# Two layers: gated delta-rule attention, then causal attention with routed experts

A Trainium2 kernel in raw Bass, and a series of changes to it. Each change is traced through the code, then its result is given.

The kernel writes one instruction queue per engine, and every order between engines comes from a `then_inc` on one queue and a `wait_ge` on another. The first layer runs over NN = 32 groups, four batch pairs times eight groups of two heads, with projections and products on TensorE, copies and table functions on ScalarE, and convolution taps, masks and subtractions on VectorE. Key and query lengths are summed by `ksel` into rows of `bank[7]` and read by `lengths1` once per pair. The triangular inverse of each group starts from 16-wide diagonal blocks in `YP` and `XP`, and the `inv_` functions join them to 32, 64 and 128 through `bank[4]`, `bank[5]` and `PP`. The second layer's attention and expert steps reuse the same eight PSUM banks and much of the same SBUF.

## The inputs

The reference program's inputs, by name, type and shape:

~~~text
L0_attn_x: float32 [8, 256, 128]
L0_attn_Wq: float32 [1024, 128]
L0_attn_Wk: float32 [1024, 128]
L0_attn_Wv: float32 [2048, 128]
L0_attn_Wb: float32 [16, 128]
L0_attn_Wa: float32 [16, 128]
L0_attn_A_log: float32 [16]
L0_attn_dt_bias: float32 [16]
L0_attn_Wo: float32 [128, 2048]
L0_attn_conv_q: float32 [1024, 4]
L0_attn_conv_k: float32 [1024, 4]
L0_attn_conv_v: float32 [2048, 4]
L0_ffn_weight: float32 [128, 128]
L1_attn_wq: float32 [128, 128]
L1_attn_wk: float32 [32, 128]
L1_attn_wv: float32 [32, 128]
L1_attn_wo: float32 [128, 128]
L1_ffn_Wr: float32 [8, 128]
L1_ffn_Wg: float32 [8, 512, 128]
L1_ffn_Wu: float32 [8, 512, 128]
L1_ffn_Wd: float32 [8, 128, 512]
~~~

## The kernel

This version passes the check below. Parts that the changes do not touch are left out, as marked.

~~~python
import concourse.bass as bass
from concourse import mybir
from contextlib import ExitStack
import struct
F32 = mybir.dt.float32
BF16 = mybir.dt.bfloat16
ALU = mybir.AluOpType
ACT = mybir.ActivationFunctionType
AX = mybir.AxisListType
NB, T, D = 8, 256, 128
H, DK, DV = 16, 64, 128
NE, DFF = 8, 512
NP = NB // 2
NT = 16
GH = 2
NG = H // GH
NJ = GH * 4
NN = NP * NG
RK = 10
LAG = 9
def flat(a):
    names = "abcde"[:len(a.shape) - 1]
    return a.rearrange("p " + " ".join(names) + " -> p (" + " ".join(names) + ")")
def program(nc, x_d, wqkv_d, conv_d, wab_d, gate_d, wo_d, sgn_d, awq_d, awk_d, awv_d, awo_d,
            wr_d, wg_d, wu_d, wd_d, acst_d, ident_d, bmask_d, emask_d, lmask_d, sel_d, reset_d, tri_d, amask_d, out_d):
    with ExitStack() as ctx:
        def sb(name, shape, dt=F32):
            return ctx.enter_context(nc.sbuf_tensor(name, shape, dt))
        def sem(name):
            return ctx.enter_context(nc.semaphore(name))
        bank = [ctx.enter_context(nc.psum_tensor(f"bank{i}", [128, 512], F32)) for i in range(8)]
        X = sb("X", [128, NT, 128])
        ident = sb("ident", [128, 128])
        identb = sb("identb", [128, 128], BF16)
        emask = sb("emask", [128, 256])
        emaskb = sb("emaskb", [128, 2, 128], BF16)
        lmask = sb("lmask", [128, 2, 64])
        sel = sb("sel", [128, 78])
        wab = sb("wab", [128, 96])
        cst = sb("cst", [128, 1])
        nh = sb("nh", [128, 8])
        conv = sb("conv", [128, 32, 4])
        acst = sb("acst", [128, 5])
        WQ = sb("WQ", [128, 6144])
        wqkv = WQ[:, 0:4096]
        wo = WQ[:, 4096:6144].rearrange("p (h d) -> p h d", h=H)
        SM = sb("SM", [128, 6405])
        gB, gE = SM[32:48, 0:512], SM[32:48, 512:1024]
        gx, gl, gc, gn, reset = (SM[0:80, o:o + 512] for o in (3072, 3584, 4096, 4608, 5120))
        spl = SM[0:80, 5632:6400].bitcast(BF16).rearrange("p (k t) -> p k t", k=3)
        gate = SM[0:80, 6400:6405]
        CRt = SM[0:6, 0:1024].bitcast(BF16).rearrange("p (s h t) -> p s h t", s=2, h=GH)
        DRt = SM[0:6, 1024:3072].bitcast(BF16).rearrange("p (s h b k t) -> p s h b k t", s=2, h=GH, b=2, k=2)
        KQ = sb("KQ", [128, RK, 2, 2, 256])
        AMt = sb("AM", [128, 3, GH, 2, 768])
        YF = sb("YF", [128, NJ, 128])
        YP = sb("YP", [128, NJ, 64])
        XP = sb("XP", [128, NJ, 64])
        SU = sb("SU", [128, 1056])
# ... lines 60 to 63 left out
        bmask = sb("bmask", [128, 64])
        idle = sb("idle", [128, 512], BF16)
        ones = sb("ones", [128, 32])
        ST = sb("ST", [128, 8, 32])
        scratch = nc.dram_tensor("scratch", (4, 12, 32, 32), F32, kind="Internal").ap()
        PP = sb("PP", [128, NJ, 64])
        Vt = sb("V", [128, 4, GH, 4, 128])
        U = sb("U", [128, GH, 4, 128])
# ... lines 72 to 80 left out
        RR = sb("RR", [128, 2, 4, GH])
        KQf = flat(KQ[:, :, :, :, :])
        wg = KQf[:, 0:4096].rearrange("p (e f) -> p e f", e=NE)
        wu = KQf[:, 4096:8192].rearrange("p (e f) -> p e f", e=NE)
# ... lines 85 to 93 left out
        wd = WQ[:, 0:4096].rearrange("p (e f d) -> p e f d", e=NE, f=4)
        AMf = flat(AMt[:, :, :, :, :])
        HB = [AMf[:, 4096 + i * 512:4608 + i * 512] for i in range(8)]
        Vf, YFf, kyf, vyf = flat(Vt[:, :, :, :, :]), flat(YF[:, :, :]), flat(ky[:, :, :, :]), flat(vy[:, :, :, :])
        PT = [[AMf[:, i * 512:(i + 1) * 512] for i in range(8)], [Vf[:, i * 512:(i + 1) * 512] for i in range(8)]]
        MXP = [SM[:, o:o + 1024].bitcast(BF16).rearrange("p (c x m n) -> p c x m n", c=2, x=2, m=4) for o in (0, 1024)]
        QT = [SM[:, o:o + 1024].bitcast(BF16).rearrange("p (x m t) -> p x m t", x=2, m=4) for o in (2048, 3072)]
        KT = [SM[:, o:o + 256].bitcast(BF16).rearrange("p (x t) -> p x t", x=2) for o in (4096, 4352)]
        VZ = [SM[:, o:o + 256].rearrange("p (c g d) -> p c g d", c=2, g=4) for o in (4608, 4864)]
        kb = [SM[:, 5120:5632], SU[:, 0:512]]
        MXf = [SM[:, o:o + 32] for o in (5632, 5664)]
        MX = [m.rearrange("p (c x m g) -> p c x m g", c=2, x=2, m=4) for m in MXf]
        CT = [flat(U[:, :, :, :]).rearrange("p (c n) -> p c n", c=2), AMf[:, 8192:9216].rearrange("p (c n) -> p c n", c=2)]
        RC = [flat(YP[:, :, :]), YFf[:, 0:512]]
        ab = [[kc[:, i, :] for i in range(2)], [kyf[:, i * 512:i * 512 + 512] for i in range(2)]]
        yb = [[vc[:, i, :] for i in range(2)], [vyf[:, i * 512:i * 512 + 512] for i in range(2)]]
        RG = [et[:, 0, :], et[:, 1, :], qb[:, 0, :], qb[:, 1, :]]
        CMP = flat(XP[:, :, :])[:, 0:256].rearrange("p (t a b) -> p t a b", t=4, a=8)
        CM2 = flat(XP[:, :, :])[:, 256:512].rearrange("p (t a b) -> p t a b", t=4, a=8)
        LG = sb("LG", [128, 4, 8])
        SC = sb("SC", [128, 4, 8])
        S1 = sb("S1", [128, 4])
        CB = sb("CB", [128, 2, 4, 8])
# ... lines 117 to 144 left out
        def ct_of(t):
            return (1 - t % 2) * 8 + (t // 2) % 8
        def squares_of(t):
            return (et, vc)[t // 2 % 2][:, t % 2, :] if t < NK0 else kc[:, t % 2, :]
        def ky_of(t):
            return (ky, vy)[t // 2 % 2 if t < NK0 else 0][:, t % 2]
        def kc_of(t):
            return (kc, qb)[t // 2 % 2 if t < NK0 else 0][:, t % 2, :]
        def kbank(t):
            return bank[t % 2 if t < NK0 else 3 - t % 2]
        def vbank(v):
            return bank[2 * (v % 2)]
        def wbank(n, hh):
            return bank[1 if hh and n < NN - 3 else 4]
        def wide(b):
            return b[:, :].rearrange("p (j n) -> p j n", j=NJ)
        def mask(lv, q):
            return lmask[q, lv:lv + 1, :].to_broadcast([q.stop - q.start, NJ, 64])
        def N4(n):
            return AMt[:, n % 3].rearrange("p h b (c n) -> p (h b) c n", c=3)
        def OT(n):
            return Vt[:, n % 4].rearrange("p h t n -> p h (t n)")
        ALL = slice(0, 128)
        NORMS = [(a, p, 4 * p, 4, xT[:, p % 3, :]) for a, p in
# ... lines 169 to 174 left out
        NI = {(a, i): k for k, (a, i, _, _, _) in enumerate(NORMS)}
        GAP = {}
# ... lines 177 to 185 left out
        def gap(s, kind):
            k, v = GAP[s] if s in GAP else (None, None)
            return v if k == kind else None
        GROUPS = [(g, c) for g in range(4) for c in range(2)]
        BSTEPS = [(0, g, 0) for g in range(4)] + [(1, g, m0) for g in range(4) for m0 in (0, 2)]
        STEPS = [("norm", 0), ("kv", 0)] + [("q", r) for r in range(4)] + [("max", k) for k in range(12)]
        STEPS += [("turn", k) for k in range(4)] + [("exp", a) for a in range(6)] + [("sum", 0), ("exp", 6), ("pv", 0)]
        STEPS += [("exp", a) for a in range(7, 12)] + [("sum", 1), ("pv", 1), ("fin", 0)]
        DSTEPS = [(0, g, 0) for g in range(4)] + [(1, g, t) for g in range(4) for t in range(2)]
        SH, NA = 8, 40
        ITEMS = {}
# ... lines 197 to 199 left out
        NIT = max(ITEMS) + 1
        NORM_AT = {NA * q + 33: ("at", q + 1) for q in range(NP - 1)}
        NORM_EX = {NA * (p + 1) + 10: ("ex", p) for p in range(NP)}
        MORE = {NN + LAG: (0, 8), NN + LAG + 1: (8, 10), NN + LAG + 2: (18, 8)}
        DRAIN = 26
        def step(it, ch):
            q, i = (it - SH * ch) // NA, (it - SH * ch) % NA
            return (q,) + STEPS[i] if 0 <= q < NP and i < len(STEPS) else (0, "none", 0)
# ... lines 208 to 219 left out
        def bank5(j):
            return bank[5] if j > 1 else bank[3]
        def bankP(q, ch):
            return bank[6 + ch] if q or ch else bank[2]
        def read5(use):
            if use[0] in ("at", "ex"):
                return s_nxT, NI[use] + 1
            if use[0] == "router":
                return s_rd, 11 * use[1] + 1
            return s_b5, len([u for u in USE5[:USE5.index(use) + 1] if u[0] in ("kv", "sum", "fin")])
        def free5(use):
            i = USE5.index(use)
            return read5(USE5[i - 1]) if i else (s_am, 6 * NN)
        NS_SET = 9
        ONES = struct.unpack("f", struct.pack("I", 0x3F803F80))[0]
        NSU = 29
# ... lines 236 to 238 left out
        def _(e):
# ... lines 240 to 244 left out
            e.dma_start(gate[:, 0:3], gate_d).then_inc(l_gate, 16)
            e.dma_start(sel[:, :], sel_d).then_inc(l_sel, 16)
            e.dma_start(emask[:, :], emask_d).then_inc(l_em, 16)
            e.dma_start(bmask[:, :], bmask_d).then_inc(l_idp, 16)
# ... lines 249 to 253 left out
            e.wait_ge(s_zero, 4)
            def rows(n):
                p, g, sl = n // NG, n % NG, n % 2
                hs = [slice(32 * k + g * GH, 32 * k + g * GH + GH) for k in range(3)]
# ... lines 258 to 279 left out
            def weights():
                e.wait_ge(s_gk, 3 * (NN - 2))
                for dst, src in ((flat(awq), awq_d), (flat(awk), awk_d), (awv, awv_d), (wr, wr_d), (flat(tri), tri_d), (amask, amask_d),
                                 (flat(awo), awo_d)):
                    e.dma_start(dst, src).then_inc(l_aw, 16)
            def rows_first():
# ... lines 286 to 295 left out
            for n in range(NN):
                blocks(n)
                if n + 1 < NN: rows(n + 1)
                if n == NN - 3: weights()
            e.wait_ge(s_gk, 3 * NN)
# ... lines 301 to 311 left out
        def _(e):
            def norm(key, b, free, value):
                i = NI[key]
                _, _, _, w, _ = NORMS[i]
                e.wait_ge(s_nxn, i + 1)
                if i != 1:
                    e.wait_ge(free, value)
                if i:
                    e.wait_ge(s_nxT, i)
                for k in range(w):
                    ins = e.transpose(b[:, k * 128:(k + 1) * 128], xn[:, k, :], ident[:, :])
                ins.then_inc(s_ntr, 1)
            def gap_wait(s):
                p = gap(s, "gates")
                if p is not None:
                    e.wait_ge(s_gd, 7 * p + 2)
                key = gap(s, "norm")
                if key is not None:
                    e.wait_ge(s_nxT, NI[key] + 1)
                p = gap(s, "signed")
                if p is not None:
                    e.wait_ge(s_sgx, p + 1)
            def kproj(t):
                p, g = t // 16, t // 2 - LAG - 1
                if t % 16 == 0:
                    e.wait_ge(s_nxT, NI["l0", p] + 1)
                if t >= NK0:
                    if t % 2:
                        e.wait_ge(s_vtap, 2 * g + 2)
                    else:
                        e.wait_ge(s_am, 6 * g + 5)
                elif t >= 2:
                    e.wait_ge(s_ktap, t - 1)
                ct = ct_of(t)
                e.matmul(kbank(t)[:, :], wqkv[:, ct * 128:(ct + 1) * 128], xT[:, p % 3, :],
                         start=True, stop=True).then_inc(s_kproj, 1)
            def ksel(t):
                i8, kq, p = (t // 2) % 8, t % 2, t // 16
                rows, o = (bank[7][64:80, :], 16) if kq else (bank[7][0:64, :], 64)
                if p and i8 == 0:
                    e.wait_ge(s_gn, p)
                e.wait_ge(s_ksq, t + 1)
                e.matmul(rows, sel[:, 14 - 2 * i8:14 - 2 * i8 + o], squares_of(t), start=i8 == 0, stop=i8 == 7).then_inc(s_ksel, 1)
            def gates(p):
                if p:
                    e.wait_ge(s_vV, 2 * (NG * p + 2 - LAG))
                b = bank[0 if p else 2]
                e.matmul(b[0:80, :], wab[:, 0:80], xT[:, p % 3, :], start=True, stop=True).then_inc(s_gab, 1)
                e.matmul(b[96:112, :], wab[:, 80:96], xT[:, p % 3, :], start=True, stop=True).then_inc(s_gab, 1)
            def vproj(v):
                n, hh = v // 2, v % 2
                ct = 16 + v % 16
                if hh:
                    e.wait_ge(s_exp, 6 * n + 6)
                else:
                    if n:
                        e.wait_ge(s_vV, v)
                    else:
# ... lines 370 to 383 left out
            def spans(i):
                return [(i, 0, 0, 512)] if i < 2 else [(0, 128, 0, 256), (1, 128, 256, 256)]
            def decay(n, i, hh):
                q, sl = 6 * n + 2 * i + hh, n % 2
                CR, DR = CRt[:, sl], DRt[:, sl]
# ... lines 389 to 395 left out
                for k, (b, s0, o, w) in enumerate(spans(i)):
                    e3 = bank[2][:, o:o + w].rearrange("p (k t) -> p k t", k=2)
                    e.matmul(e3, CR[0:6, hh, b * 256 + s0:b * 256 + s0 + 128], DR[0:6, hh, b, :, s0:256],
                             start=k == 0, stop=False, skip_group_check=True)
                    ins = e.matmul(e3[:, :, 0:128], identb[:, :], emaskb[:, :, :], start=False, stop=True,
                                   skip_group_check=True)
                ins.then_inc(s_ge, 1)
            def gram(n, i):
# ... lines 404 to 408 left out
                        e.wait_ge(s_x, 8 * (n - 3))
                if n or i:
                    e.wait_ge(s_am, 6 * n + 2 * i)
                for b, s0, o, w in spans(i):
                    for hh in range(GH):
                        hp = 64 * hh
                        k3 = bank[(3, 1)[hh]][:, o:o + w].rearrange("p (k t) -> p k t", k=2)
                        ins = e.matmul(k3, KQ[hp:hp + 64, m, b, 0, s0:s0 + 128], KQ[hp:hp + 64, m, b, :, s0:256],
                                       start=True, stop=True)
                ins.then_inc(s_gk, 1)
            def block_of(n, j, q, a):
                return N4(n)[64 * q:64 * q + 64, j // 2, j % 2, a:a + 64]
            def fill(k):
                for _ in range(k):
                    e.matmul(bank[7][96:128, :], identb[:, 0:32], idle[:, :], start=True, stop=True)
            def inv_a(n, lv):
                if lv == 0 and n >= 2:
                    e.wait_ge(s_x, 8 * (n - 2) + (4 if n < NN - 1 else 8))
                elif lv == 0 and n:
                    e.wait_ge(s_in, n)
                elif lv:
                    e.wait_ge(s_ip, 2 * n + 1)
                e.wait_ge(s_ix, 2 * n + lv + 1)
                for j in range(NJ):
                    for q in range(2):
                        pq = slice(64 * q, 64 * q + 64)
                        ins = e.matmul(bank[4][pq, j * 64:j * 64 + 64], block_of(n, j, q, 64 * q), XP[pq, j, :],
                                       start=True, stop=True)
                ins.then_inc(s_ia, 1)
            def inv_b(n, lv):
                if n and lv == 0:
                    e.wait_ge(s_yfo, n)
                e.wait_ge(s_ip, 2 * n + lv + 1)
                for j in range(NJ):
                    for q in range(2):
                        pq = slice(64 * q, 64 * q + 64)
                        ins = e.matmul(bank[5][pq, j * 64:j * 64 + 64], PP[pq, j, :], YP[pq, j, :], start=True, stop=True)
                if lv == 1:
                    for j in range(NJ):
                        ins = e.matmul(bank[4][0:64, j * 64:j * 64 + 64], YP[0:64, j, :], PP[0:64, j, :],
                                       start=True, stop=True)
                ins.then_inc(s_ib, 1)
            def inv_c(n):
                e.wait_ge(s_id, n + 1)
                for j in range(NJ):
                    ins = e.matmul(bank[4][64:128, j * 64:j * 64 + 64], block_of(n, j, 0, 64), XP[0:64, j, :],
                                   start=True, stop=True)
                ins.then_inc(s_ic, 1)
            def inv_d(n):
                e.wait_ge(s_in, n + 1)
                for j in range(NJ):
                    ins = e.matmul(bank[5][0:64, j * 64:j * 64 + 64], PP[64:128, j, :], YP[64:128, j, :],
                                   start=True, stop=True)
                ins.then_inc(s_yfd, 1)
            def solve1(n):
                V = Vt[:, n % 4]
# ... lines 465 to 473 left out
            def solve2(n):
                AM = AMt[:, n % 3]
                e.wait_ge(s_u1, n + 1)
                for k in range(2 * GH):
                    ins = e.matmul(bank[6][:, k * 128:(k + 1) * 128], AM[:, k // 2, k % 2, 128:256],
                                   U[:, k // 2, 2 * (k % 2), :], start=True, stop=True)
                ins.then_inc(s_v2p, 1)
            def solve3(n):
                V = Vt[:, n % 4]
                e.wait_ge(s_v2, n + 1)
                for k in range(2 * GH):
                    ins = e.matmul(bank[6][:, k * 128:(k + 1) * 128], YF[:, 2 * k + 1, :], V[:, k // 2, 2 * (k % 2) + 1, :],
                                   start=True, stop=True)
                ins.then_inc(s_u2p, 1)
            def out(n, hh):
                AM = AMt[:, n % 3]
# ... lines 490 to 500 left out
            def squares(n):
                e.wait_ge(s_ot, 2 * n + 2)
                qv = flat(qb[:, :, :]).rearrange("p (x a i) -> p x a i", a=4, i=32)
                for a in range(4):
                    ins = e.matmul(bank[6][32 * a:32 * a + 32, 0:256].rearrange("p (x i) -> p x i", i=32), ones[:, :], qv[:, :, a, :],
# ... lines 506 to 532 left out
            norm(("l0", 0), bank[0], l_x, 16)
            e.wait_ge(l_wq, 16)
            for t in range(NK0):
                kproj(t)
                if t == 1:
                    e.wait_ge(l_wab, 16)
                    gates(0)
                    e.wait_ge(l_sel, 16)
                if t >= 4 and t % 2 == 0:
                    ksel(t - 4)
                    ksel(t - 3)
                if t == 13:
                    norm(("l0", 1), bank[5], s_nxn, 2)
                if t == 2:
                    e.wait_ge(s_set, NS_SET - 1)
                if t >= 2:
                    fill(2)
            for t in range(NK0 - 4, NK0):
                ksel(t)
            e.wait_ge(l_wo, 16)
            e.wait_ge(s_zero, 4)
            def att(ch, it):
                q, kind, k = step(it, ch)
                j = 2 * q + ch
                x = xT[:, 2, 256 * ch:256 * ch + 256]
                b, b5 = bankP(q, ch), bank5(j)
                if kind == "kv":
                    if q:
                        e.wait_ge(s_dc[ch], 2 * q)
                    elif ch:
                        e.wait_ge(s_gn, NP)
# ... lines 564 to 585 left out
                elif kind == "max":
# ... lines 587 to 598 left out
                    diagonal = b[:, :].rearrange("p (m t) -> p m t", m=per)[:, :, n - 128:n]
                    e.matmul(diagonal, identb[:, :], amaskT.unsqueeze(1).to_broadcast([128, per, 128]),
                             start=False, stop=True, skip_group_check=True).then_inc(s_bm[ch], 1)
                elif kind == "turn":
# ... lines 603 to 607 left out
                    for m in range(2):
                        for c in range(2):
                            ins = e.matmul(b[:, m * 256 + c * 128:m * 256 + c * 128 + 128], MXP[ch][:, c, y, 2 * m2 + m, :],
                                           identb[:, :], start=True, stop=True)
                    ins.then_inc(s_ct[ch], 1)
                elif kind == "exp":
# ... lines 614 to 650 left out
            def warm():
                e.matmul(bank[1][96:128, :], identb[:, 0:32], idle[:, :], start=True, stop=True)
# ... lines 653 to 708 left out
            def more(s, k):
                first, n = MORE[s] if s in MORE else (0, 0)
                if k < n:
                    iteration(first + k)
# ... lines 713 to 771 left out
        def _(e):
            def norm(key):
                i = NI[key]
                _, _, _, w, home = NORMS[i]
                e.wait_ge(s_ntr, i + 1)
                b = bank[0] if i != 1 and i <= NI["at", 0] else bank[5]
                return e.activation(home[:, 0:w * 128], b[:, 0:w * 128], ACT.Copy).then_inc(s_nxT, 1)
            def kcopy(t):
                e.wait_ge(s_kproj, t + 1)
# ... lines 781 to 785 left out
                if t >= NK0:
                    e.wait_ge(s_ksel, t - 1)
                e.activation(kc_of(t), kbank(t)[:, :], ACT.Copy, scale=conv[:, ct_of(t), 3:4]).then_inc(s_ktap, 1)
            def ktanh(t):
                e.wait_ge(s_kconv, 3 * t + 3)
                e.activation(ky_of(t)[:, :, 3:259], kc_of(t).rearrange("p (b t) -> p b t", b=2), ACT.Tanh).then_inc(s_ktanh, 1)
            def ksq(t):
                e.wait_ge(s_kfin, t + 1)
                if 4 <= t < NK0:
                    e.wait_ge(s_ksel, t - 3)
                e.activation(squares_of(t).rearrange("p (b t) -> p b t", b=2), KQ[:, (t // 2) % RK, :, t % 2, :], ACT.Square).then_inc(s_ksq, 1)
            def vcopy(v):
                e.wait_ge(s_vproj, v + 1)
# ... lines 799 to 805 left out
                else:
                    e.wait_ge(s_ksel, NK0)
                e.activation(vc[:, v % 2, :], vbank(v)[:, :], ACT.Copy, scale=conv[:, 16 + v % 16, 3:4]).then_inc(s_vtap, 1)
            def vtanh(v):
                e.wait_ge(s_vconv, 3 * v + 3)
                e.activation(vy[:, v % 2, :, 3:259], vc[:, v % 2, :].rearrange("p (b t) -> p b t", b=2), ACT.Tanh).then_inc(s_vtanh, 1)
            def vV(v):
                n, hh = v // 2, v % 2
                e.wait_ge(s_vtr, v + 1)
                if n >= 4:
                    e.wait_ge(s_wo, 2 * (n - 4) + 2)
                e.activation(Vt[:, n % 4, hh, :, :], bank[0][:, :].rearrange("p (t n) -> p t n", t=4), ACT.Copy).then_inc(s_vV, 1)
# ... lines 818 to 826 left out
            def gates2(p):
                a = 6 * p
                e.wait_ge(s_ga, a + 3)
                e.activation(gE, gE, ACT.Ln, bias=cst[32:48, 0:1]).then_inc(s_ga, 1)
                e.wait_ge(s_ga, a + 4)
                e.activation(gl, gl, ACT.Ln, bias=cst[0:80, 0:1]).then_inc(s_ga, 1)
            def lengths1(p):
                e.wait_ge(s_gn, p + 1)
                e.activation(gn, gn, ACT.Ln).then_inc(s_gl, 1)
            def lengths2(p):
                if p:
                    e.wait_ge(s_rows[0], 144 * 4 * p)
                    e.wait_ge(s_rows[1], 144 * 4 * p)
                e.wait_ge(s_gs, 3 * p + 1)
                e.activation(spl[:, 0, :], gn, ACT.Copy).then_inc(s_gl, 1)
            def lengths3(p):
                e.wait_ge(s_gs, 3 * p + 2)
                e.activation(spl[:, 1, :], gn, ACT.Copy).then_inc(s_gl, 1)
            def exp(n, i):
# ... lines 846 to 849 left out
                else:
                    e.wait_ge(s_ksel, NK0)
                e.activation(et[:, q % 2, :], bank[2][:, :], ACT.Exp).then_inc(s_exp, 1)
            def inv_yf(n):
                e.wait_ge(s_iy, 2 * n + 2)
                if n:
                    e.wait_ge(s_u2p, n)
                e.activation(YF[0:64, :, 0:64], YP[0:64], ACT.Copy).then_inc(s_yfc, 1)
                e.activation(YF[64:128, :, 64:128], YP[64:128], ACT.Copy).then_inc(s_yfc, 1)
            def inv_n(n):
                e.wait_ge(s_ic, n + 1)
                e.activation(PP[64:128], wide(bank[4])[64:128], ACT.Copy, scale=-1.0).then_inc(s_in, 1)
            def inv_o(n):
                e.wait_ge(s_yfd, n + 1)
                if n:
                    e.wait_ge(s_u2p, n)
                e.activation(YF[0:64, :, 64:128], wide(bank[5])[0:64], ACT.Copy).then_inc(s_yfo, 1)
            def u1(n):
                e.wait_ge(s_u1p, n + 1)
                if n:
                    e.wait_ge(s_o, 2 * n)
                e.activation(U[:, :, 0:4:2, :], bank[6][:, :].rearrange("p (h b n) -> p h b n", h=GH, b=2), ACT.Copy).then_inc(s_u1, 1)
            def u2(n):
                e.wait_ge(s_u2p, n + 1)
                e.activation(U[:, :, 1:4:2, :], bank[6][:, :].rearrange("p (h b n) -> p h b n", h=GH, b=2), ACT.Copy).then_inc(s_u2, 1)
            def ot(n, hh):
                e.wait_ge(s_o, 2 * n + hh + 1)
                if n:
                    e.wait_ge(s_ms, n)
                e.activation(qb[:, hh, :], bank[6][:, :], ACT.Square).then_inc(s_osq, 1)
                e.activation(OT(n)[:, hh, :], bank[6][:, :], ACT.Copy).then_inc(s_ot, 1)
# ... lines 881 to 917 left out
            def split2(q, ch, i):
                f = 5 * q + i
                e.wait_ge(s_ay[ch], f + 1)
                e.activation(ab[ch][f % 2].bitcast(BF16)[:, 512:1024], yb[ch][f % 2], ACT.Copy).then_inc(s_a2[ch], 1)
# ... lines 922 to 938 left out
            def relu(p, ex, jj):
                f = 32 * p + 4 * ex + jj
                e.wait_ge(s_g, f + 1)
                if f >= 4:
                    e.wait_ge(s_h, f - 3)
                e.activation(RG[f % 4], bank[f % 2][:, :], ACT.Relu).then_inc(s_rg, 1)
# ... lines 945 to 957 left out
            def more(s, k):
                first, n = MORE[s] if s in MORE else (0, 0)
                if k < n:
                    iteration(first + k)
# ... lines 962 to 1014 left out
        def _(e):
            def norm(key):
                i = NI[key]
                _, _, t0, w, _ = NORMS[i]
                if key[0] == "sg":
                    e.wait_ge(s_x, 8 * NG * (key[1] + 1))
                elif key[0] == "at":
                    e.wait_ge(s_sgx, key[1] + 1)
                s = st[:, i % 2, :]
                st6, mv, rs = (s[:, o:o + k * 4].rearrange("p (k w) -> p k w", k=4) for o, k in ((0, 6), (24, 2), (32, 2)))
                for k in range(w):
                    ins = e.bn_stats(st6[:, k, :], X[:, t0 + k, :])
                ins.then_inc(s_nst, 1)
                e.wait_ge(s_nst, i + 1)
                for k in range(w):
                    ins = e.bn_aggr(mv[:, k, :], st6[:, k, :])
                ins.then_inc(s_nag, 1)
                e.wait_ge(s_nag, i + 1)
                e.tensor_scalar(rs[:, 0:w, 0], mv[:, 0:w, 1], 1e-5, None, ALU.add).then_inc(s_nvar, 1)
            def norm2(key):
                i = NI[key]
# ... lines 1036 to 1044 left out
            def k2(t):
                return kc_of(t).rearrange("p (b t) -> p b t", b=2)
            def v2(v):
                return vc[:, v % 2, :].rearrange("p (b t) -> p b t", b=2)
            def tap(c, y, ct, s_c, v, k):
                if k:
                    e.wait_ge(s_c, 3 * v + k)
                e.scalar_tensor_tensor(c, y[:, :, k:k + 256], conv[:, ct, k:k + 1], c, ALU.mult, ALU.add).then_inc(s_c, 1)
            def kconv(t, taps=range(3)):
                if 0 in taps:
                    e.wait_ge(s_kcopy, t + 1)
                    e.wait_ge(s_ktap, t + 1)
                for k in taps:
                    tap(k2(t), ky_of(t), ct_of(t), s_kconv, t, k)
            def kfin(t):
                m = t // 2
                e.wait_ge(s_ktanh, t + 1)
                if m >= RK:
                    e.wait_ge(s_gk, 3 * (m - RK) + 3)
                e.scalar_tensor_tensor(KQ[:, m % RK, :, t % 2, :], ky_of(t)[:, :, 3:259], 1.0, k2(t), ALU.add, ALU.mult).then_inc(s_kfin, 1)
            def vconv(v):
                e.wait_ge(s_vcopy, v + 1)
                e.wait_ge(s_vtap, v + 1)
                for k in range(3):
                    tap(v2(v), vy[:, v % 2], 16 + v % 16, s_vconv, v, k)
            def vfin(v):
                e.wait_ge(s_vtanh, v + 1)
                e.scalar_tensor_tensor(v2(v), vy[:, v % 2, :, 3:259], 1.0, v2(v), ALU.add, ALU.mult).then_inc(s_vfin, 1)
            def gates1(p):
                e.wait_ge(s_gab, 2 * p + 2)
                b = bank[0 if p else 2]
                e.tensor_scalar(gx, b[0:80, :], gate[:, 1:2], None, ALU.add).then_inc(s_gd, 1)
                e.tensor_copy(gB, b[96:112, :]).then_inc(s_gd, 1)
            def gates2(p):
# ... lines 1079 to 1081 left out
                e.wait_ge(s_gd, d + 3)
                e.tensor_scalar(gl, gl, gate[:, 4:5], None, ALU.mult).then_inc(s_gd, 1)
                e.scalar_tensor_tensor(gE, gB, 0.0, gE, ALU.min, ALU.subtract).then_inc(s_gd, 1)
                e.wait_ge(s_gd, d + 4)
                e.tensor_tensor_scan(gc, reset, gl, 0.0, ALU.mult, ALU.add).then_inc(s_gd, 1)
                e.wait_ge(s_gd, d + 6)
                e.scalar_tensor_tensor(gc[32:48, :], gE, 0.6931471805599453, gc[32:48, :], ALU.add, ALU.add).then_inc(s_gd, 1)
            def lengths1(p):
                e.wait_ge(s_ksel, 16 * p + 16)
                e.tensor_scalar(gn, bank[7][0:80, :], 1e-12, None, ALU.max).then_inc(s_gn, 1)
            def lengths2(p):
                e.wait_ge(s_gl, 3 * p + 1)
                e.wait_ge(s_gd, 7 * p + 7)
                e.scalar_tensor_tensor(gn, gn, -0.5, gc, ALU.mult, ALU.add).then_inc(s_gs, 1)
            def lengths3(p):
                e.wait_ge(s_gl, 3 * p + 2)
                e.tensor_tensor(gn, gn, spl[:, 0, :], ALU.subtract).then_inc(s_gs, 1)
            def lengths4(p):
                e.wait_ge(s_gl, 3 * p + 3)
                e.tensor_tensor(spl[:, 2, :], gn, spl[:, 1, :], ALU.subtract).then_inc(s_gs, 1)
            def am(n, i):
                q = 6 * n + i
                part, hh = i // 2, i % 2
                AM = AMt[:, n % 3]
# ... lines 1106 to 1115 left out
            def inv_0(n):
# ... lines 1117 to 1119 left out
                e.wait_ge(s_su, NSU * n + NSU)
                TT = flat(PP[:, :, :]).rearrange("p (t m) -> p t m", t=16)
                e.transpose(TT, sub.rearrange("p a r t -> p t a r")[:, 0:16, :, :]).then_inc(s_tt, 1)
                e.wait_ge(s_tt, n + 1)
                e.tensor_tensor(YP[:, :, :].rearrange("p j (x t) -> p j x t", x=4),
                                       TT[:, :, 0:8].rearrange("p t m -> p m t").unsqueeze(2).to_broadcast([128, NJ, 4, 16]),
                                       bmask[:, :].rearrange("p (x t) -> p x t", x=4).unsqueeze(1).to_broadcast([128, NJ, 4, 16]),
                                       ALU.mult).then_inc(s_i0, 1)
                e.wait_ge(s_i0, n + 1)
                e.transpose(XP[:, :, :], YP[:, :, :]).then_inc(s_ix, 1)
            def inv_p(n, lv):
                e.wait_ge(s_ia, 2 * n + lv + 1)
                e.tensor_tensor(PP[:, :, :], wide(bank[4]), mask(lv, ALL), ALU.mult).then_inc(s_ip, 1)
            def inv_y(n, lv):
                e.wait_ge(s_ib, 2 * n + lv + 1)
                e.tensor_tensor(YP[:, :, :], YP[:, :, :], wide(bank[5]), ALU.subtract).then_inc(s_iy, 1)
                if lv == 0:
                    e.wait_ge(s_iy, 2 * n + 1)
                    e.transpose(XP[:, :, :], YP[:, :, :]).then_inc(s_ix, 1)
                else:
                    e.tensor_tensor(XP[0:64], XP[0:64], wide(bank[4])[0:64], ALU.subtract).then_inc(s_id, 1)
            def solve2(n):
                V = Vt[:, n % 4]
                e.wait_ge(s_v2p, n + 1)
                e.tensor_tensor(V[:, :, 1:4:2, :], V[:, :, 1:4:2, :], bank[6][:, :].rearrange("p (h b n) -> p h b n", h=GH, b=2),
                                ALU.subtract).then_inc(s_v2, 1)
            def rms(n):
                e.wait_ge(s_ms, n + 1)
                e.transpose(ST[:, :, :], bank[6][:, 0:256].rearrange("p (x i) -> p x i", i=32)).then_inc(s_mt, 1)
                e.wait_ge(s_mt, n + 1)
                if n:
                    e.wait_ge(s_r2, n)
                e.tensor_scalar(RR[:, 0, :, :], ST[:, :, 0].rearrange("p (h t) -> p t h", h=GH), 1.0 / 128, 1e-6,
                                ALU.mult, ALU.add).then_inc(s_r1, 1)
            def wout(n, hh):
                p, f = n // NG, 2 * n + hh
# ... lines 1156 to 1164 left out
            def signed(p, b):
                e.wait_ge(s_sgp, p + 1)
                e.tensor_tensor(X[:, 4 * p:4 * p + 4, :], X[:, 4 * p:4 * p + 4, :], b[:, :].rearrange("p (t n) -> p t n", t=4),
                                ALU.add).then_inc(s_sgx, 1)
# ... lines 1169 to 1174 left out
            e.wait_ge(l_id, 16)
            e.tensor_copy(identb[:, :], ident[:, :]).then_inc(s_set, 1)
            norm2(("l0", 0))
            e.memset(idle[:, :], 0.0).then_inc(s_set, 1)
            e.memset(ones[:, :], 1.0).then_inc(s_set, 1)
            e.wait_ge(l_cv, 16)
            e.tensor_scalar(conv[:, :, :], conv[:, :, :], 0.5, None, ALU.mult).then_inc(s_set, 1)
            e.wait_ge(s_set, NS_SET - 1)
            for t in range(NK0):
# ... lines 1184 to 1195 left out
                if t == 3:
                    e.wait_ge(s_gexp, 1)
                    e.tensor_scalar(gate[:, 4:5], gate[:, 3:4], gate[:, 2:3], None, ALU.mult).then_inc(s_set, 1)
                    gates1(0)
                if t == 6:
# ... lines 1201 to 1230 left out
            def top(q, ch):
                to = lambda r: MXP[ch].rearrange("p c x m (g n) -> p (c x m) g n", g=2)[:, :, :, 48 + r]
                mx3 = MXf[ch].rearrange("p (y g) -> p y g", g=2)
                e.wait_ge(s_bx[ch], 12 * q + 12)
                e.tensor_scalar(MXf[ch], MXf[ch], -1.0, None, ALU.mult).then_inc(s_tp[ch], 1)
                e.wait_ge(s_tp[ch], 2 * q + 1)
                e.tensor_copy(to(0), mx3).then_inc(s_cm[ch], 1)
                e.wait_ge(s_cm[ch], 3 * q + 1)
                e.tensor_tensor(mx3, mx3, to(0), ALU.subtract).then_inc(s_tp[ch], 1)
                e.wait_ge(s_tp[ch], 2 * q + 2)
                e.tensor_copy(to(1), mx3).then_inc(s_cm[ch], 1)
                e.wait_ge(s_cm[ch], 3 * q + 2)
                e.tensor_tensor(to(2), mx3, to(1), ALU.subtract).then_inc(s_cm[ch], 1)
            def att(ch, it):
                q, kind, k = step(it, ch)
# ... lines 1246 to 1288 left out
            def router(p):
# ... lines 1290 to 1296 left out
                e.wait_ge(s_rd, a + 2)
                e.tensor_tensor(LG[:, :, :], LG[:, :, :], S1[:, :].unsqueeze(2).to_broadcast([128, 4, 8]), ALU.subtract).then_inc(s_rd, 1)
            def router2(p):
                a, r = 11 * p, 10 * p
                C = CB[:, p % 2]
# ... lines 1302 to 1325 left out
                e.wait_ge(s_cb, 4 * p + 1)
                e.tensor_scalar(S1[:, :], S1[:, :], 1.1920928955078125e-07, None, ALU.add).then_inc(s_cb, 1)
                e.wait_ge(s_cb, 4 * p + 2)
                e.reciprocal(S1[:, :], S1[:, :]).then_inc(s_cb, 1)
# ... lines 1330 to 1371 left out
            def more(s, k):
                first, n = MORE[s] if s in MORE else (0, 0)
                if k < n:
                    iteration(first + k)
# ... lines 1376 to 1435 left out
        def _(e):
            def norm(key):
                i = NI[key]
                _, _, _, w, _ = NORMS[i]
                rs = st[:, i % 2, 32:40].rearrange("p (k w) -> p k w", k=4)
                e.wait_ge(s_nvar, i + 1)
                if i:
                    e.wait_ge(s_nrs, i)
                e.tensor_tensor(rs[:, 0:w, 0], rs[:, 0:w, 0], nh[:, 0:w], ALU.pow).then_inc(s_nrs, 1)
# ... lines 1445 to 1452 left out
            def substitute(n):
# ... lines 1454 to 1458 left out
                for k in range(14, 0, -1):
# ... lines 1460 to 1465 left out
                    e.tensor_tensor(sub[:, :, 0:k, k + 1:16], sub[:, :, 0:k, k + 1:16], tmp[:, :, 0:k, 0:15 - k],
                                    ALU.subtract).then_inc(s_su, 1)
            norm(("l0", 1))
            for s in range(LAG, NN + LAG + 3):
# ... lines 1470 to 1479 left out
                if g < NN: substitute(g)
                if gap(s + 1, "norm") is not None:
                    norm(gap(s + 1, "norm"))
            e.wait_ge(s_r2, NN)
            for key in [k[:2] for k in NORMS[NI["sg", NP - 1]:]]:
                norm(key)
def kernel(**inputs):
    import numpy as np
    import concourse.bacc as _bacc
    from concourse import mybir as _mybir
    from concourse.bass_utils import run_bass_kernel_spmd as _run
    i = {k: np.asarray(v) for k, v in inputs.items()}
    c = np.ascontiguousarray
    f4 = np.float32
    r = np.arange(128)
    arrays = {
        "x": i["L0_attn_x"],
        "wqkv": np.concatenate([i["L0_attn_Wq"].T, i["L0_attn_Wk"].T, i["L0_attn_Wv"].T], axis=1),
        "conv": np.concatenate([i["L0_attn_conv_q"], i["L0_attn_conv_k"], i["L0_attn_conv_v"]]).reshape(32, 128, 4).transpose(1, 0, 2),
        "wo": i["L0_attn_Wo"].T.reshape(16, 128, 128).transpose(1, 0, 2),
        "sgn": i["L0_ffn_weight"].T,
        "awq": i["L1_attn_wq"].T.reshape(128, 2, 2, 4, 8).transpose(0, 1, 3, 2, 4).reshape(128, 128),
        "awk": i["L1_attn_wk"].T,
        "awv": i["L1_attn_wv"].T,
        "wr": i["L1_ffn_Wr"].T,
        "wg": i["L1_ffn_Wg"].transpose(2, 0, 1),
        "wu": i["L1_ffn_Wu"].transpose(2, 0, 1),
        "wd": i["L1_ffn_Wd"].transpose(2, 0, 1).reshape(4, 128, 8, 128).transpose(1, 2, 0, 3),
    }
    s, t = r[:, None], r[None, :]
    lm = np.zeros((128, 6, 64), f4)
    for lv in range(6):
        m = 1 << lv
        a, b = (s % 64) // m, t[:, :64] // m
        lm[:, lv, :] = (a % 2 == 1) & (b == a - 1)
    lm[:, 0, :] = (s % 2 == 0) & (t[:, :64] == s % 64 + 1)
    col = np.arange(78)[None, :] - 14 - s // 64
    sel = ((col == 0) | (col == 32)).astype(f4)
    wab = np.zeros((128, 96), f4)
    gate = np.zeros((80, 3), f4)
    for o, sign in ((0, 1), (32, -1), (64, -1)):
        wab[:, o:o + 16] = i["L0_attn_Wa"].T
        gate[o:o + 16] = np.stack([i["L0_attn_A_log"], i["L0_attn_dt_bias"], np.full(16, sign, f4)], axis=1)
    wab[:, 80:96] = i["L0_attn_Wb"].T
    reset = np.ones((80, 512), f4)
    reset[:, ::256] = 0
    e = np.arange(8)
    tri = np.stack([e[None, :] < e[:, None], e[None, :] > e[:, None]]).astype(f4)
    part = np.array([[0, 0, 1, 0, 2, 1], [0, 1, 0, 2, 0, 1]])
    acst = np.zeros((128, 5), f4)
    for k in range(96):
        row = 64 * (k // 48) + k % 48
        for side in range(2):
# ... lines 1533 to 1535 left out
    arrays |= {
        "acst": acst,
        "ident": np.eye(128, dtype=f4),
        "bmask": -(s % 64 // 16 == t[:, :64] // 16).astype(f4),
        "emask": np.concatenate([np.where(t <= s, f4(-1e30), f4(0)), np.where(t < s, f4(-1e30), f4(0))], axis=1),
        "lmask": lm,
        "sel": sel,
        "wab": wab,
        "gate": gate,
        "reset": reset,
        "tri": np.broadcast_to(tri, (128, 2, 8, 8)).reshape(128, 128),
    }
    for k in ("awq", "awk"):
        w = np.zeros((128, arrays[k].shape[1] // 8, 64), f4)
        w[:, :, :48] = np.tile(arrays[k].reshape(128, -1, 8), (1, 1, 6))
        arrays[k] = w.reshape(128, -1)
    w = np.zeros((4, 32, 4, 128), f4)
    w[:, :8] = i["L1_attn_wo"].T.reshape(4, 4, 8, 128).transpose(0, 2, 1, 3)
    arrays["awo"] = w.reshape(128, 512)
    bits = (np.where(s < t, f4(-1e30), f4(0)).view(np.uint32) >> 16).astype(np.uint16)
    arrays["amask"] = c(bits).view(np.float32)
    order = ("x", "wqkv", "conv", "wab", "gate", "wo", "sgn", "awq", "awk", "awv", "awo", "wr", "wg", "wu", "wd", "acst", "ident",
             "bmask", "emask", "lmask", "sel", "reset", "tri", "amask")
    arrays = {k: arrays[k] for k in order}
    nc = _bacc.Bacc("TRN2", target_bir_lowering=False, num_devices=1)
    arrays = {f"in_{k}_dram": c(v) for k, v in arrays.items()}
    args = [nc.dram_tensor(k, v.shape, _mybir.dt.from_np(v.dtype), kind="ExternalInput").ap() for k, v in arrays.items()]
    out = nc.dram_tensor("out_0_dram", (NB, T, D), _mybir.dt.float32, kind="ExternalOutput").ap()
    program(nc, *args, out)
    res = _run(nc, [arrays], core_ids=[0])
    return res.results[0]["out_0_dram"]
~~~

## The check

Each version is built for the chip and then run in the instruction-level simulator with its race detector on. The run must end, and the outputs must be finite and agree with the reference within bounds. A version can fail by a data race (a PSUM bank conflict among them), a semaphore race, a deadlock, NaN or inf, wrong values, a read of memory that it has not written, or a refusal by the build. The simulator fills memory that was never written with NaN and refuses most reads of bytes that still belong to an earlier tile.

## Change 1, to the kernel above

~~~diff
--- before.py
+++ after.py
@@ -35,7 +35,7 @@
         emask = sb("emask", [128, 256])
         emaskb = sb("emaskb", [128, 2, 128], BF16)
         lmask = sb("lmask", [128, 2, 64])
-        sel = sb("sel", [128, 78])
+        sel = sb("sel", [128, 30])
         wab = sb("wab", [128, 96])
         cst = sb("cst", [128, 1])
         nh = sb("nh", [128, 8])
@@ -347,11 +347,12 @@
                          start=True, stop=True).then_inc(s_kproj, 1)
             def ksel(t):
                 i8, kq, p = (t // 2) % 8, t % 2, t // 16
-                rows, o = (bank[7][64:80, :], 16) if kq else (bank[7][0:64, :], 64)
                 if p and i8 == 0:
                     e.wait_ge(s_gn, p)
                 e.wait_ge(s_ksq, t + 1)
-                e.matmul(rows, sel[:, 14 - 2 * i8:14 - 2 * i8 + o], squares_of(t), start=i8 == 0, stop=i8 == 7).then_inc(s_ksel, 1)
+                for o in ((64,) if kq else (0, 32)):
+                    ins = e.matmul(bank[7][o:o + 16, :], sel[:, 14 - 2 * i8:30 - 2 * i8], squares_of(t), start=i8 == 0, stop=i8 == 7)
+                ins.then_inc(s_ksel, 1)
             def gates(p):
                 if p:
                     e.wait_ge(s_vV, 2 * (NG * p + 2 - LAG))
@@ -421,6 +422,9 @@
             def fill(k):
                 for _ in range(k):
                     e.matmul(bank[7][96:128, :], identb[:, 0:32], idle[:, :], start=True, stop=True)
+            def half(a, lv, odd):
+                m = 16 << lv
+                return a.rearrange("p (x y t) -> p x y t", y=2, t=m)[:, :, odd, :]
             def inv_a(n, lv):
                 if lv == 0 and n >= 2:
                     e.wait_ge(s_x, 8 * (n - 2) + (4 if n < NN - 1 else 8))
@@ -432,8 +436,8 @@
                 for j in range(NJ):
                     for q in range(2):
                         pq = slice(64 * q, 64 * q + 64)
-                        ins = e.matmul(bank[4][pq, j * 64:j * 64 + 64], block_of(n, j, q, 64 * q), XP[pq, j, :],
-                                       start=True, stop=True)
+                        ins = e.matmul(half(bank[4][pq, j * 64:j * 64 + 64], lv, 0), block_of(n, j, q, 64 * q),
+                                       half(XP[pq, j, :], lv, 0), start=True, stop=True)
                 ins.then_inc(s_ia, 1)
             def inv_b(n, lv):
                 if n and lv == 0:
@@ -442,10 +446,11 @@
                 for j in range(NJ):
                     for q in range(2):
                         pq = slice(64 * q, 64 * q + 64)
-                        ins = e.matmul(bank[5][pq, j * 64:j * 64 + 64], PP[pq, j, :], YP[pq, j, :], start=True, stop=True)
+                        ins = e.matmul(half(bank[5][pq, j * 64:j * 64 + 64], lv, 1), PP[pq, j, :], half(YP[pq, j, :], lv, 1),
+                                       start=True, stop=True)
                 if lv == 1:
                     for j in range(NJ):
-                        ins = e.matmul(bank[4][0:64, j * 64:j * 64 + 64], YP[0:64, j, :], PP[0:64, j, :],
+                        ins = e.matmul(bank[4][0:64, j * 64:j * 64 + 32], YP[0:64, j, :], PP[0:64, j, 0:32],
                                        start=True, stop=True)
                 ins.then_inc(s_ib, 1)
             def inv_c(n):
@@ -545,6 +550,8 @@
                     norm(("l0", 1), bank[5], s_nxn, 2)
                 if t == 2:
                     e.wait_ge(s_set, NS_SET - 1)
+                    for o in (0, 32, 64):
+                        e.matmul(bank[7][o:o + 32, :], identb[:, 0:32], idle[:, :], start=True, stop=True)
                 if t >= 2:
                     fill(2)
             for t in range(NK0 - 4, NK0):
@@ -1132,12 +1139,15 @@
                 e.tensor_tensor(PP[:, :, :], wide(bank[4]), mask(lv, ALL), ALU.mult).then_inc(s_ip, 1)
             def inv_y(n, lv):
                 e.wait_ge(s_ib, 2 * n + lv + 1)
-                e.tensor_tensor(YP[:, :, :], YP[:, :, :], wide(bank[5]), ALU.subtract).then_inc(s_iy, 1)
+                odd = lambda a: a.rearrange("p (j y t) -> p j y t", y=2, t=16 << lv)[:, :, 1, :]
+                y = odd(flat(YP[:, :, :]))
+                e.tensor_tensor(y, y, odd(bank[5][:, :]), ALU.subtract).then_inc(s_iy, 1)
                 if lv == 0:
                     e.wait_ge(s_iy, 2 * n + 1)
                     e.transpose(XP[:, :, :], YP[:, :, :]).then_inc(s_ix, 1)
                 else:
-                    e.tensor_tensor(XP[0:64], XP[0:64], wide(bank[4])[0:64], ALU.subtract).then_inc(s_id, 1)
+                    e.tensor_tensor(XP[0:64, :, 0:32], XP[0:64, :, 0:32], wide(bank[4])[0:64, :, 0:32],
+                                    ALU.subtract).then_inc(s_id, 1)
             def solve2(n):
                 V = Vt[:, n % 4]
                 e.wait_ge(s_v2p, n + 1)
@@ -1513,8 +1523,7 @@
         a, b = (s % 64) // m, t[:, :64] // m
         lm[:, lv, :] = (a % 2 == 1) & (b == a - 1)
     lm[:, 0, :] = (s % 2 == 0) & (t[:, :64] == s % 64 + 1)
-    col = np.arange(78)[None, :] - 14 - s // 64
-    sel = ((col == 0) | (col == 32)).astype(f4)
+    sel = (np.arange(30)[None, :] - 14 == s // 64).astype(f4)
     wab = np.zeros((128, 96), f4)
     gate = np.zeros((80, 3), f4)
     for o, sign in ((0, 1), (32, -1), (64, -1)):
~~~

The change narrows the `ksel`, `inv_a` and `inv_b` matmuls and the `inv_y` subtractions, shrinks `sel`, and adds three `idle` matmuls into `bank[7]`. Two things are to be checked: whether every row of `bank[7][0:80]` that `lengths1` reads has been written with finite values, and whether every column of `bank[4]` that `inv_p` reads has been written with finite values.

At `t == 2` the three `idle` matmuls write zeros into `bank[7][o:o + 32, :]` for o = 0, 32 and 64, so rows 0–95 are written on all 512 columns. `ksel(0)` follows at t = 4, and the `ksel` matmuls overwrite rows 0–15, 32–47 and 64–79. `lengths1` reads 80 rows that hold sums or zeros, so this place holds.

At level 0, `half` has m = 16, and `inv_a(0, 0)` writes columns 0–15 and 32–47 of each 64-column block, 256 of 512 columns. For n = 0 neither the `s_x` nor the `s_in` branch applies, so no earlier user of the bank is waited for. The prologue targets banks 0, 1, 2, 5 and 7, and `wbank` serves a group's output, which needs that group's inverse first.

VectorE passes `s_ia` at 1, and `inv_p(0, 0)` reads the whole of `wide(bank[4])`. Columns 16–31 and 48–63 of every block were never written. The zeros of `lmask` are no shield.

Verdict: it reads memory that it has not written, or goes out of bounds.

Result: the version read memory that it had not written, or went out of bounds.

~~~text
RuntimeError: Attempt to read data for psum tensor bank4 (id: 5) accessed memory that's partially uninitialized
~~~

## Change 2, to the kernel above

~~~diff
--- before.py
+++ after.py
@@ -35,7 +35,7 @@
         emask = sb("emask", [128, 256])
         emaskb = sb("emaskb", [128, 2, 128], BF16)
         lmask = sb("lmask", [128, 2, 64])
-        sel = sb("sel", [128, 78])
+        sel = sb("sel", [128, 30])
         wab = sb("wab", [128, 96])
         cst = sb("cst", [128, 1])
         nh = sb("nh", [128, 8])
@@ -347,11 +347,12 @@
                          start=True, stop=True).then_inc(s_kproj, 1)
             def ksel(t):
                 i8, kq, p = (t // 2) % 8, t % 2, t // 16
-                rows, o = (bank[7][64:80, :], 16) if kq else (bank[7][0:64, :], 64)
                 if p and i8 == 0:
                     e.wait_ge(s_gn, p)
                 e.wait_ge(s_ksq, t + 1)
-                e.matmul(rows, sel[:, 14 - 2 * i8:14 - 2 * i8 + o], squares_of(t), start=i8 == 0, stop=i8 == 7).then_inc(s_ksel, 1)
+                for o in ((64,) if kq else (0, 32)):
+                    ins = e.matmul(bank[7][o:o + 16, :], sel[:, 14 - 2 * i8:30 - 2 * i8], squares_of(t), start=i8 == 0, stop=i8 == 7)
+                ins.then_inc(s_ksel, 1)
             def gates(p):
                 if p:
                     e.wait_ge(s_vV, 2 * (NG * p + 2 - LAG))
@@ -421,6 +422,9 @@
             def fill(k):
                 for _ in range(k):
                     e.matmul(bank[7][96:128, :], identb[:, 0:32], idle[:, :], start=True, stop=True)
+            def half(a, lv, odd):
+                m = 16 << lv
+                return a.rearrange("p (x y t) -> p x y t", y=2, t=m)[:, :, odd, :]
             def inv_a(n, lv):
                 if lv == 0 and n >= 2:
                     e.wait_ge(s_x, 8 * (n - 2) + (4 if n < NN - 1 else 8))
@@ -432,8 +436,8 @@
                 for j in range(NJ):
                     for q in range(2):
                         pq = slice(64 * q, 64 * q + 64)
-                        ins = e.matmul(bank[4][pq, j * 64:j * 64 + 64], block_of(n, j, q, 64 * q), XP[pq, j, :],
-                                       start=True, stop=True)
+                        ins = e.matmul(half(bank[4][pq, j * 64:j * 64 + 64], lv, 0), block_of(n, j, q, 64 * q),
+                                       half(XP[pq, j, :], lv, 0), start=True, stop=True)
                 ins.then_inc(s_ia, 1)
             def inv_b(n, lv):
                 if n and lv == 0:
@@ -442,10 +446,11 @@
                 for j in range(NJ):
                     for q in range(2):
                         pq = slice(64 * q, 64 * q + 64)
-                        ins = e.matmul(bank[5][pq, j * 64:j * 64 + 64], PP[pq, j, :], YP[pq, j, :], start=True, stop=True)
+                        ins = e.matmul(half(bank[5][pq, j * 64:j * 64 + 64], lv, 1), PP[pq, j, :], half(YP[pq, j, :], lv, 1),
+                                       start=True, stop=True)
                 if lv == 1:
                     for j in range(NJ):
-                        ins = e.matmul(bank[4][0:64, j * 64:j * 64 + 64], YP[0:64, j, :], PP[0:64, j, :],
+                        ins = e.matmul(bank[4][0:64, j * 64:j * 64 + 32], YP[0:64, j, :], PP[0:64, j, 0:32],
                                        start=True, stop=True)
                 ins.then_inc(s_ib, 1)
             def inv_c(n):
@@ -545,6 +550,9 @@
                     norm(("l0", 1), bank[5], s_nxn, 2)
                 if t == 2:
                     e.wait_ge(s_set, NS_SET - 1)
+                    for o in (0, 32, 64):
+                        e.matmul(bank[7][o:o + 32, :], identb[:, 0:32], idle[:, :], start=True, stop=True)
+                    e.matmul(bank[4][:, :], identb[:, :], idle[:, :], start=True, stop=True)
                 if t >= 2:
                     fill(2)
             for t in range(NK0 - 4, NK0):
@@ -1132,12 +1140,15 @@
                 e.tensor_tensor(PP[:, :, :], wide(bank[4]), mask(lv, ALL), ALU.mult).then_inc(s_ip, 1)
             def inv_y(n, lv):
                 e.wait_ge(s_ib, 2 * n + lv + 1)
-                e.tensor_tensor(YP[:, :, :], YP[:, :, :], wide(bank[5]), ALU.subtract).then_inc(s_iy, 1)
+                odd = lambda a: a.rearrange("p (j y t) -> p j y t", y=2, t=16 << lv)[:, :, 1, :]
+                y = odd(flat(YP[:, :, :]))
+                e.tensor_tensor(y, y, odd(bank[5][:, :]), ALU.subtract).then_inc(s_iy, 1)
                 if lv == 0:
                     e.wait_ge(s_iy, 2 * n + 1)
                     e.transpose(XP[:, :, :], YP[:, :, :]).then_inc(s_ix, 1)
                 else:
-                    e.tensor_tensor(XP[0:64], XP[0:64], wide(bank[4])[0:64], ALU.subtract).then_inc(s_id, 1)
+                    e.tensor_tensor(XP[0:64, :, 0:32], XP[0:64, :, 0:32], wide(bank[4])[0:64, :, 0:32],
+                                    ALU.subtract).then_inc(s_id, 1)
             def solve2(n):
                 V = Vt[:, n % 4]
                 e.wait_ge(s_v2p, n + 1)
@@ -1513,8 +1524,7 @@
         a, b = (s % 64) // m, t[:, :64] // m
         lm[:, lv, :] = (a % 2 == 1) & (b == a - 1)
     lm[:, 0, :] = (s % 2 == 0) & (t[:, :64] == s % 64 + 1)
-    col = np.arange(78)[None, :] - 14 - s // 64
-    sel = ((col == 0) | (col == 32)).astype(f4)
+    sel = (np.arange(30)[None, :] - 14 == s // 64).astype(f4)
     wab = np.zeros((128, 96), f4)
     gate = np.zeros((80, 3), f4)
     for o, sign in ((0, 1), (32, -1), (64, -1)):
~~~

The change narrows the `ksel`, `inv_a` and `inv_b` matmuls and the `inv_y` subtractions, shrinks `sel`, and adds `idle` matmuls into `bank[7]` and `bank[4]` at `t == 2`. Two things are to be checked: whether the `bank[4]` columns that `inv_a` skips are finite at every `inv_p`, and whether the `bank[7]` rows that `ksel` skips are finite at every `lengths1`.

Behind `e.wait_ge(s_set, NS_SET - 1)`, the matmul of `identb` with the zero `idle` writes all of `bank[4]`. Matmuls complete in program order (the Trainium skill, "PSUM — Partial Sum Buffer"), so `inv_a(0, 0)` comes later. It skips columns 16–31 and 48–63 of each block, which hold zeros. Level 1 skips 32–63, which hold zeros and level 0's products, and later groups find zeros or finite products there. For m = 16 and 32 `lm` is one only where a is odd and `b == a - 1`, in even column blocks, so `inv_p` makes every skipped column 0. `YP` is block-diagonal, so the odd rows of `PP` yield only odd columns, which `inv_b` writes and `inv_y` subtracts. At level 1 `PP` is 0 in columns 32–63, so the `XP` subtraction may skip them.

The other three matmuls zero rows 0–95 of `bank[7]` before `ksel(0)` at t = 4. `ksel` writes rows 0–15, 32–47 and 64–79; `start` clears bits, not data, so rows 16–31 and 48–63 stay zero. The slice of `sel` puts each sum in row 2 * i8 + s // 64. `lengths1` lifts the zeros to 1e-12, and `ACT.Ln` stays finite.

Verdict: it passes the check.

Result: the version passed the check.

## Change 3, on top of change 2

~~~diff
--- before.py
+++ after.py
@@ -436,8 +436,8 @@
                 for j in range(NJ):
                     for q in range(2):
                         pq = slice(64 * q, 64 * q + 64)
-                        ins = e.matmul(half(bank[4][pq, j * 64:j * 64 + 64], lv, 0), block_of(n, j, q, 64 * q),
-                                       half(XP[pq, j, :], lv, 0), start=True, stop=True)
+                        ins = e.matmul(bank[4][pq, j * 64:j * 64 + 64], block_of(n, j, q, 64 * q), XP[pq, j, :],
+                                       start=True, stop=True)
                 ins.then_inc(s_ia, 1)
             def inv_b(n, lv):
                 if n and lv == 0:
~~~

The change lets `inv_a` again multiply all 64 columns of each `XP` block into `bank[4]`, while `inv_b` and `inv_y` keep their halves. Two things are to be checked: whether the `lmask` product in `inv_p` yields the same `PP` from the wider `bank[4]` result, and whether the wider write to `bank[4]` is ordered after every earlier reader of those columns.

Column c of each product block depends on column c of `XP` alone. Columns 0–15 and 32–47 at level 0, and 0–31 at level 1, therefore get the same sums as from the narrow operand. The added columns read `XP` values that `e.transpose(XP[:, :, :], YP[:, :, :])` wrote on all 64 columns, so they are finite. For m = 16 and 32 `lm` is one only where a is odd and `b == a - 1`, an even column block. In the added columns `inv_p` multiplies a finite sum by 0, and `PP` is unchanged.

Up to the last `inv_a`, `bank[4]` is read by `inv_p`, by the `XP` subtraction in `inv_y`, by `inv_n`, and for the output through `wbank`. Level 1 waits for `s_ip` at 2n + 1, after `inv_p(n, 0)` has read every column. For n = 1, `s_in` at 1 closes the chain `s_ip`, `s_ib`, `s_id`, `s_ic`, `s_in` of group 0. For n >= 2 the output is freed by `s_x`. The other three readers each take columns 0–15 in the same instruction as the rest, so the order that protects those columns protects the added ones.

Verdict: it passes the check.

Result: the version passed the check.

## Change 4, to the kernel above

~~~diff
--- before.py
+++ after.py
@@ -351,7 +351,9 @@
                 if p and i8 == 0:
                     e.wait_ge(s_gn, p)
                 e.wait_ge(s_ksq, t + 1)
-                e.matmul(rows, sel[:, 14 - 2 * i8:14 - 2 * i8 + o], squares_of(t), start=i8 == 0, stop=i8 == 7).then_inc(s_ksel, 1)
+                for o in ((64,) if kq else (0, 32)):
+                    ins = e.matmul(bank[7][o:o + 16, :], sel[:, 14 - 2 * i8:30 - 2 * i8], squares_of(t), start=i8 == 0, stop=i8 == 7)
+                ins.then_inc(s_ksel, 1)
             def gates(p):
                 if p:
                     e.wait_ge(s_vV, 2 * (NG * p + 2 - LAG))
~~~

The change replaces each `ksel` matmul by 16-row matmuls into `bank[7]`, two for an even `t` and one for an odd, and leaves `sel` at 78 columns. Two things are to be checked: whether every row of `bank[7][0:80]` that `lengths1` reads has been written, and whether the 16-column slice of `sel` puts each head's sum in the row that `gn` expects.

Each even t now writes `bank[7][o:o + 16, :]` for o = 0 and 32, and each odd t for o = 64. That is rows 0–15, 32–47 and 64–79. `fill` adds rows 96–127, and the second layer's use of `bank[7]` in `att` stands behind `e.wait_ge(s_gn, NP)`, after all four `lengths1`. `lengths1(0)` waits for `s_ksel` at 16, one increment for each of t = 0 to 15, and then takes `bank[7][0:80, :]` in one instruction. Rows 16–31 and 48–63, 32 of the 80, have never been written at that read.

The 78-column `sel` holds ones at columns 14 + s // 64 and 46 + s // 64. The slice ends at 30 - 2 * i8, so it meets only the first pair and puts the sum in row 2 * i8 + s // 64 of each target. The head rows are right.

The slices `hs` start at 32 * k + g * GH and name no row of 16–31 or 48–63, so on a chip the stale words would stay in lanes that carry no head. The check still refuses the read of unwritten memory.

Verdict: it reads memory that it has not written, or goes out of bounds.

Result: the version read memory that it had not written, or went out of bounds.

~~~text
RuntimeError: Attempt to read data for psum tensor bank7 (id: 8) accessed memory that's partially uninitialized
~~~

## Change 5, on top of change 2

~~~diff
--- before.py
+++ after.py
@@ -446,11 +446,10 @@
                 for j in range(NJ):
                     for q in range(2):
                         pq = slice(64 * q, 64 * q + 64)
-                        ins = e.matmul(half(bank[5][pq, j * 64:j * 64 + 64], lv, 1), PP[pq, j, :], half(YP[pq, j, :], lv, 1),
-                                       start=True, stop=True)
+                        ins = e.matmul(bank[5][pq, j * 64:j * 64 + 64], PP[pq, j, :], YP[pq, j, :], start=True, stop=True)
                 if lv == 1:
                     for j in range(NJ):
-                        ins = e.matmul(bank[4][0:64, j * 64:j * 64 + 32], YP[0:64, j, :], PP[0:64, j, 0:32],
+                        ins = e.matmul(bank[4][0:64, j * 64:j * 64 + 64], YP[0:64, j, :], PP[0:64, j, :],
                                        start=True, stop=True)
                 ins.then_inc(s_ib, 1)
             def inv_c(n):
~~~

The change lets `inv_b` again write all 64 columns of each block in `bank[5]` and, at level 1, in `bank[4][0:64]`, while `inv_y` still subtracts halves. Two things are to be checked: whether the halves that `inv_y` subtracts are all that `YP` and `XP` need, and whether the wider writes to `bank[4]` and `bank[5]` come after every earlier reader of those columns.

`PP` has nonzero rows only in odd blocks, because `lm` at m = 16 and 32 asks for `a % 2 == 1`. `YP` is block-diagonal, in 16-wide blocks from `bmask` and in 32-wide blocks after level 0, so its odd rows reach only odd columns. The even halves of `bank[5]` come out zero, and the odd halves are the whole update of `YP`. At level 1 `PP` is masked to zero in columns 32–63, so `bank[4][0:64]` is zero there and `XP[0:64, :, 0:32]` is all that changes.

`inv_o(n - 1)` reads every column of `bank[5][0:64]`, and `e.wait_ge(s_yfo, n)` stands before `inv_b(n, 0)`. At n = 0 the earlier reader is one ScalarE copy that takes odd and even halves together, so the order that protects the odd ones covers both. Level 1 waits for `s_ip` at 2n + 2. That needs `inv_a(n, 1)`, held on `s_ix` at 2n + 2, which rises only after `e.wait_ge(s_iy, 2 * n + 1)`, so `inv_y(n, 0)` has read. The same `s_ip` count shows that `inv_p(n, 1)` has read `bank[4]`.

Verdict: it passes the check.

Result: the version passed the check.

## Change 6, on top of change 2

~~~diff
--- before.py
+++ after.py
@@ -1140,9 +1140,7 @@
                 e.tensor_tensor(PP[:, :, :], wide(bank[4]), mask(lv, ALL), ALU.mult).then_inc(s_ip, 1)
             def inv_y(n, lv):
                 e.wait_ge(s_ib, 2 * n + lv + 1)
-                odd = lambda a: a.rearrange("p (j y t) -> p j y t", y=2, t=16 << lv)[:, :, 1, :]
-                y = odd(flat(YP[:, :, :]))
-                e.tensor_tensor(y, y, odd(bank[5][:, :]), ALU.subtract).then_inc(s_iy, 1)
+                e.tensor_tensor(YP[:, :, :], YP[:, :, :], wide(bank[5]), ALU.subtract).then_inc(s_iy, 1)
                 if lv == 0:
                     e.wait_ge(s_iy, 2 * n + 1)
                     e.transpose(XP[:, :, :], YP[:, :, :]).then_inc(s_ix, 1)
~~~

The change makes `inv_y` subtract all of `bank[5]` from all of `YP`, while `inv_b` still writes only the odd halves of each block. Two things are to be checked: whether the wider read of `bank[5]` is ordered by `s_ib` and `s_iy` against the matmuls that write it, and whether the `bank[5]` columns that `inv_b` skips hold zero at each `inv_y`.

`inv_y` waits for `s_ib` at 2n + lv + 1, which `inv_b` raises on its last matmul, and matmuls complete in program order (the Trainium skill, "TensorE: Matmul & The Clock Gate"). After level 0 the next write is `inv_b(n, 1)`. It waits for `s_ip` at 2n + 2, hence for `inv_a(n, 1)` and `s_ix` at 2n + 2, which rises only after `e.wait_ge(s_iy, 2 * n + 1)`. The wider read is ordered there.

`inv_b` writes columns 16–31 and 48–63 of each block at level 0, and 32–63 at level 1. At `inv_y(0, 0)`, columns 0–15 and 32–47 still hold the transposes that `norm(("l0", 1), bank[5], s_nxn, 2)` placed at t = 13. Four transposes of 128 columns fill the bank with normalised activations, which are not zero, and `YP` loses them.

In every group, level 1 leaves columns 16–31 as `inv_b(n, 0)` wrote them. `inv_y(n, 0)` has already subtracted that product, and `inv_y(n, 1)` subtracts it a second time. `inv_yf` copies `YP` into `YF`, so the solves use finite but false inverses.

Verdict: it gives wrong values.

Result: the version gave wrong values.

~~~text
output 0 (8, 256, 128): relative error 5.287e-01 (under 2e-2 is asked for); farthest at (5, 200, 97): -22.525188446044922 for 37.786537170410156
~~~
